# Prologue rescheduling: first group's normalised rows handed over chunk by chunk, query projection moved ahead of the second transposes and late modulation, and DMA and semaphore regrouping

A Trainium2 kernel in raw Bass, reviewed for correctness before it was run.

## The reference

~~~python
import numpy as np
import jax
import jax.numpy as jnp
def _softmax(x, axis=-1):
    return jax.nn.softmax(x, axis=axis)
def _gelu(x):
    return jax.nn.gelu(x, approximate=True)
def _silu(x):
    return jax.nn.silu(x)
def _sigmoid(x):
    return jax.nn.sigmoid(x)
def _layernorm(x, axis=-1, eps=1e-05):
    m = jnp.mean(x, axis=axis, keepdims=True)
    v = jnp.var(x, axis=axis, keepdims=True)
    return (x - m) / jnp.sqrt(v + eps)
def _scatter_add(tgt, idx, src, axis=0):
    return tgt.at[idx].add(src)
def _segment_sum(src, seg, n):
    return jax.ops.segment_sum(src, seg, n)
kernel_name = 'mk_adaln_d1_jaxref_r2_58bae6'
def setup_inputs(seed: int=0):
    np.random.seed(seed)
    _w = jnp.asarray
    def _L0_attn_setup():
        import jax, jax.numpy as jnp
        import numpy as np
        B, T, D, H = (4, 512, 512, 16)
        key = jax.random.key(seed)
        ks = jax.random.split(key, 7)
        x = jax.random.normal(ks[0], (B, T, D), dtype=jnp.float32)
        scale = 0.02
        Wq = jax.random.normal(ks[1], (D, D), dtype=jnp.float32) * scale
        Wk = jax.random.normal(ks[2], (D, D), dtype=jnp.float32) * scale
        Wv = jax.random.normal(ks[3], (D, D), dtype=jnp.float32) * scale
        bq = jax.random.normal(ks[4], (D,), dtype=jnp.float32) * scale
        bk = jax.random.normal(ks[5], (D,), dtype=jnp.float32) * scale
        bv = jax.random.normal(ks[6], (D,), dtype=jnp.float32) * scale
        temperature = jnp.ones((H, 1, 1), dtype=jnp.float32)
        return {'x': x, 'Wq': Wq, 'bq': bq, 'Wk': Wk, 'bk': bk, 'Wv': Wv, 'bv': bv, 'temperature': temperature}
    _L0_attn_in = _L0_attn_setup()
    def _L0_ffn_setup():
        import jax, jax.numpy as jnp
        import numpy as np
        CAPACITY_FACTOR = 0.5
        key = jax.random.key(seed)
        ks = jax.random.split(key, 5)
        B, S, D, F = (4, 2048, 512, 2048)
        scale_in = 1.0 / np.sqrt(D)
        scale_ff = 1.0 / np.sqrt(F)
        return {'hidden_states': jax.random.normal(ks[0], (B, S, D), dtype=jnp.float32), 'w_router': jax.random.normal(ks[1], (D,), dtype=jnp.float32) * scale_in, 'W1': jax.random.normal(ks[2], (D, F), dtype=jnp.float32) * scale_in, 'b1': jnp.zeros((F,), dtype=jnp.float32), 'W2': jax.random.normal(ks[3], (F, D), dtype=jnp.float32) * scale_ff, 'b2': jnp.zeros((D,), dtype=jnp.float32)}
    _L0_ffn_in = _L0_ffn_setup()
    _L0_c = _w((lambda *s: np.random.randn(*s).astype(np.float32) * 0.05)(8, 512))
    _L0_wmod = _w((lambda *s: np.random.randn(*s).astype(np.float32) * 0.05)(512, 6 * 512) * 512 ** (-0.5))
    _d = {'L0_attn_x': _L0_attn_in['x'], 'L0_attn_Wq': _L0_attn_in['Wq'], 'L0_attn_bq': _L0_attn_in['bq'], 'L0_attn_Wk': _L0_attn_in['Wk'], 'L0_attn_bk': _L0_attn_in['bk'], 'L0_attn_Wv': _L0_attn_in['Wv'], 'L0_attn_bv': _L0_attn_in['bv'], 'L0_attn_temperature': _L0_attn_in['temperature'], 'L0_ffn_w_router': _L0_ffn_in['w_router'], 'L0_ffn_W1': _L0_ffn_in['W1'], 'L0_ffn_b1': _L0_ffn_in['b1'], 'L0_ffn_W2': _L0_ffn_in['W2'], 'L0_ffn_b2': _L0_ffn_in['b2'], 'L0_c': _L0_c, 'L0_wmod': _L0_wmod}
    _x0 = _d['L0_attn_x']
    _d['L0_attn_x'] = jax.random.normal(jax.random.fold_in(jax.random.key(seed), 1), (8, 1024, 512), dtype=_x0.dtype)
    del _x0
    return _d
def reference(L0_attn_x, L0_attn_Wq, L0_attn_bq, L0_attn_Wk, L0_attn_bk, L0_attn_Wv, L0_attn_bv, L0_attn_temperature, L0_ffn_w_router, L0_ffn_W1, L0_ffn_b1, L0_ffn_W2, L0_ffn_b2, L0_c, L0_wmod):
    def _L0_attn_ref(x, Wq, bq, Wk, bk, Wv, bv, temperature):
        import jax, jax.numpy as jnp
        import numpy as np
        B, T, D, H = (4, 512, 512, 16)
        b, t, d = x.shape
        h = temperature.shape[0]
        dh = d // h
        q = (x @ Wq + bq).reshape(b, h, dh, t)
        k = (x @ Wk + bk).reshape(b, h, dh, t)
        v = (x @ Wv + bv).reshape(b, h, dh, t)
        attn = jnp.einsum('bhdt,bhds->bhts', k, v) * temperature
        attn = jax.nn.softmax(attn, axis=-1)
        out = jnp.einsum('bhdt,bhts->bhds', q, attn)
        return out.reshape(b, t, d)
    def _L0_ffn_ref(hidden_states, w_router, W1, b1, W2, b2):
        import jax, jax.numpy as jnp
        import numpy as np
        CAPACITY_FACTOR = 0.5
        B, S, D = hidden_states.shape
        k = int(S * CAPACITY_FACTOR)
        scores = jnp.einsum('bsd,d->bs', hidden_states, w_router)
        top_scores, top_idx = jax.lax.top_k(scores, k)
        weights = jax.nn.sigmoid(top_scores)
        selected = jnp.take_along_axis(hidden_states, top_idx[:, :, None], axis=1)
        h = jax.nn.gelu(jnp.einsum('bkd,df->bkf', selected, W1) + b1)
        processed = jnp.einsum('bkf,fd->bkd', h, W2) + b2
        update = weights[:, :, None] * processed
        def scatter_one(xb, ib, ub):
            return xb.at[ib].add(ub)
        output = jax.vmap(scatter_one)(hidden_states, top_idx, update)
        return output
    x = L0_attn_x
    mod = (_silu(L0_c) @ L0_wmod).reshape(L0_c.shape[0], 6, 1, -1)
    sa, ca, ga, sb, cb, gb = (mod[:, 0], mod[:, 1], mod[:, 2], mod[:, 3], mod[:, 4], mod[:, 5])
    ga = (2 * (ga >= 0) - 1) * jnp.maximum(jnp.abs(ga), 0.25)
    gb = (2 * (gb >= 0) - 1) * jnp.maximum(jnp.abs(gb), 0.25)
    h = _layernorm(x, axis=-1) * (1 + ca) + sa
    x = x + ga * _L0_attn_ref(h, L0_attn_Wq, L0_attn_bq, L0_attn_Wk, L0_attn_bk, L0_attn_Wv, L0_attn_bv, L0_attn_temperature)
    h = _layernorm(x, axis=-1) * (1 + cb) + sb
    x = x + gb * _L0_ffn_ref(h, L0_ffn_w_router, L0_ffn_W1, L0_ffn_b1, L0_ffn_W2, L0_ffn_b2)
    return x
_drawn_inputs = setup_inputs
def setup_inputs(seed=0):
    import zlib
    import numpy as np
    out = dict(_drawn_inputs(seed))
    spreads = {'L0_attn_temperature': (1.0, 0.6), 'L0_ffn_b1': (0.0, 0.8), 'L0_ffn_b2': (0.0, 0.711)}
    factors = {'L0_attn_Wq': 6.634,
     'L0_attn_bq': 8.0,
     'L0_attn_Wk': 7.442,
     'L0_attn_bk': 8.0,
     'L0_attn_Wv': 7.631,
     'L0_attn_bv': 8.0}
    for name, (base, spread) in spreads.items():
        noise = np.random.default_rng([zlib.crc32(name.encode()), seed]).standard_normal(out[name].shape)
        drawn = base * np.exp(spread * noise) if base else spread * noise
        out[name] = jnp.asarray(drawn.astype(out[name].dtype))
    for name, factor in factors.items():
        out[name] = (out[name] * factor).astype(out[name].dtype)
    return out
~~~

## The kernel before

This version passed the check below.

Parts that the change does not touch are left out, as marked.

~~~python
from contextlib import ExitStack
import concourse.bass as bass
from concourse import mybir
P = 128
B, T, D = 8, 1024, 512
H = 16
DH = D // H
F = 2048
KEEP = T // 2
CC = D // P
FC = F // P
HG = P // DH
TG = HG * DH * 2
SUBS = 2
PAIRS = SUBS * (T // P)
GB = T // TG
NG = B * GB
NQ = T // P
WS = 64.0
EPS = 1e-5
SLOTS = 3
PROBS = 8
BIG = 1.0e6
GATE_MIN = 0.25
TB = T // P
KT = KEEP // P
ALU = mybir.AluOpType
ACT = mybir.ActivationFunctionType
AX = mybir.AxisListType
# ... lines 30 to 33 left out
AHEAD = 2 * SUBS
class Ranks:
    def __init__(self, nc, ctx):
        def sb(name, shape, dt=F32):
            return ctx.enter_context(nc.sbuf_tensor(name, shape, dt))
        def sem(name):
            return ctx.enter_context(nc.semaphore(name))
# ... lines 41 to 63 left out
COUNTS = 3 * TB - 1
RANK_STEPS = 4
# ... lines 66 to 97 left out
def block_phases(nc, x, w_qkv, b_qkv, temperature, w_router, w_ffn, c, w_mod, out, h_rows, mod_rows, sel_rows, score_rows, r):
# ... lines 99 to 107 left out
    with ExitStack() as ctx:
        def sb(name, shape, dt):
            return ctx.enter_context(nc.sbuf_tensor(name, shape, dt))
        def pb(name, shape):
            return ctx.enter_context(nc.psum_tensor(name, shape, F32))
        def sem(name):
            return ctx.enter_context(nc.semaphore(name))
        W_LEN, H_LEN, S_LEN, KV_LEN = 2 * CC * D, 2 * CC * 2 * P, 2 * HG * 2 * D, 4 * D
# ... lines 116 to 212 left out
        ff2_pe = sem("ff2_pe")
        acc_out = sem("acc_out")
        s_gbb2 = sem("s_gbb2")
        y_gates = sem("y_gates")
        y_base = sem("y_base")
        y_done = sem("y_done")
        s_out = [sem(f"s_out{i}") for i in range(2)]
        s_c = sem("s_c")
        s_bk = sem("s_bk")
        s_in = sem("s_in")
        s_w = [sem(f"s_w{i}") for i in range(3)]
        s_wa = [sem(f"s_wa{i}") for i in range(CC)]
        s_wb = [sem(f"s_wb{i}") for i in range(CC)]
        s_x = [sem(f"s_x{i}") for i in range(4)]
        s_ga = sem("s_ga")
        s_rows = sem("s_rows")
        s_modst = sem("s_modst")
        s_stk = [[[sem(f"s_stk{k}{i}{s}") for s in range(SUBS)] for i in range(2)] for k in range(2)]
        s_st = [sem(f"s_st{i}") for i in range(2)]
# ... lines 232 to 291 left out
        LATE_MODS = ((2, 0), (5, 3), (4, 1), (3, 2))
        UNITS = 2 * PAIRS
        RING = UNITS + 1
        T_AT = 20
        LAG = 4
# ... lines 297 to 308 left out
        ALL_PAIRS = NG * PAIRS + LAG
        ALL_FREED = SLOTS + NG * RING
        LAST = B - 1
        KEPT_AT = (6, 9, 12, 14)
        ORDER = range(B)
        KEPT_FROM = (FC - CC, FC - CC - 1)
# ... lines 315 to 324 left out
        def _(sp):
            for i in range(2):
                sp.sem_inc(s_st[i], 16)
            def load_x(i, n):
                for h2 in range(2):
                    for t in range(2):
                        at = DH * (2 * h2 + t)
                        sp.dma_start(xt[i][at:at + DH], x_g[n, h2, t]).then_inc(s_x[i], 16)
            def stage_w(k, w):
                sp.dma_start(w_stage[k], w.rearrange("(c p) n -> p c n", p=P)).then_inc(s_w[k], 16)
            load_x(0, 0)
            for cc in range(CC):
                sp.dma_start(wa_stage[:, cc], w_mod[cc * P:(cc + 1) * P, 0:2 * D]).then_inc(s_wa[cc], 16)
            sp.dma_start(bk_stage, bk.partition_broadcast(P)).then_inc(s_bk, 16)
            sp.dma_start(temp_all[:], temperature.rearrange("h a b -> (h a b)").partition_broadcast(P)).then_inc(s_bk, 16)
            stage_w(0, Wk)
            load_x(1, 1)
            stage_w(1, Wv)
            sp.dma_start(v_bias[:], bv.partition_broadcast(P)).then_inc(s_in, 16)
            with nc.allow_non_contiguous_dma(reason="512 biases, once"):
                sp.dma_start(bq_col[:], bq.rearrange("(c p) -> p c", p=P)).then_inc(s_in, 16)
            stage_w(2, Wq)
            for cc in range(CC):
                sp.dma_start(wb_stage[cc], w_mod[cc * P:(cc + 1) * P, 2 * D:6 * D]).then_inc(s_wb[cc], 16)
            load_x(2, 2)
            sp.dma_start(router_row[:], w_router.partition_broadcast(P)).then_inc(s_in, 16)
            def replicate(m_par, k, split_count, heads=range(HG)):
                src, parts = ((k16, (0, 0, 1, 1)), (v16, (0, 1, 0, 1)))[k]
                sp.wait_ge(kv_split, split_count)
                for hq in heads:
                    for blk in range(P // DH):
                        sp.dma_start(stacks[m_par][DH * blk:DH * (blk + 1), k, hq, :],
                                     src[DH * hq:DH * (hq + 1), parts[blk], :]).then_inc(s_stk[k][m_par][hq // 2], 16)
            def store_rows(n, par):
                for h2 in range(2):
# ... lines 360 to 379 left out
            def load_scores(bat):
                sp.dma_start(r.srow[:], score_rows[bat].partition_broadcast(P)).then_inc(r.s_srow, 16)
            def load_kept(n):
                with nc.allow_non_contiguous_dma(reason="number and weight of 512 tokens"):
                    sp.wait_ge(r.s_sel, 16 * TB * (n + 1))
                    sp.dma_start(kept[:, n % 2], sel_b[n]).then_inc(s_kept[n % 2], 16)
            def load_weights(j):
# ... lines 387 to 391 left out
                if j >= 2:
                    sp.wait_ge(w_lo, j - 1)
                sp.dma_start(stage[:, j % 2], src).then_inc(s_stage[j], 16)
            def body(b, last):
                ahead = [number(b * GB + g + 3 if g + 3 < GB else ((b + 1) % B) * GB + (g + 3) % GB) for g in range(GB)]
                before = [number(b * GB + g - 1 if g >= 1 else ((b + B - 1) % B) * GB + GB - 1) for g in range(GB)]
                batch_before = number((b + B - 1) % B)
                for g in range(GB):
                    if g == 0:
                        sp.wait_ge(acc_free, b * (GB * SUBS) + 2)
                        sp.dma_start(rows[:, 0, :], mod_rows[b, 0].partition_broadcast(P)).then_inc(s_ga, 16)
                    if last and g == 0:
                        sp.wait_ge(s_sc, 16 * (B - 1))
# ... lines 405 to 423 left out
                    if g == 0:
                        for j in range(1, 4):
                            sp.dma_start(rows[:, j, :], mod_rows[b, j].partition_broadcast(P)).then_inc(s_rows, 16)
                    if g == 1:
                        store_scores(batch_before)
# ... lines 429 to 432 left out
            sp.wait_ge(pv_done, ALL_PAIRS)
            sp.dma_start(b2_row, b2.partition_broadcast(P)).then_inc(s_b, 16)
            sp.dma_start(gb_row[:, 0], mod_rows[0, 3].partition_broadcast(P)).then_inc(s_gb[0], 16)
            for j in range(4, 7):
                load_weights(j)
            for n in ORDER:
# ... lines 439 to 449 left out
                if n + 1 < B:
                    if n >= 1:
                        sp.wait_ge(s_gbb2, n)
                    sp.dma_start(gb_row[:, (n + 1) % 2], mod_rows[n + 1, 3].partition_broadcast(P)).then_inc(s_gb[(n + 1) % 2], 16)
            for i in range(2):
                sp.wait_ge(s_st[i], 128 * (NG // 2 + i) + 16)
# ... lines 456 to 459 left out
        def _(pe):
            def scores_of(b, g, p, h2):
                v = ring_at(p, h2)
                hq, i = 2 * (p // NQ) + h2, p % NQ
                pe.wait_ge(slot_free, freed(b, g, v))
                for half in range(2):
                    mm = nc.tensor.matmul(slot(g, v)[:, half * D:(half + 1) * D],
                                          stacks[g % 2][:, 0, hq, i * P:(i + 1) * P],
                                          stacks[g % 2][:, 1, hq, half * D:(half + 1) * D], start=True, stop=True)
                mm.then_inc(score_pe, 1)
            def kv_slice(par, kk, dst=pj[:]):
                w, p = (wk16, wv16)[kk // 2], kk % 2
                terms = [(cc, a, z) for cc in range(CC) for a, z in ((0, 0), (1, 0), (0, 1))]
                for t, (cc, a, z) in enumerate(terms):
                    mm = nc.tensor.matmul(dst, hT16[par][:, a, cc, p * P:(p + 1) * P], w[:, z, cc, :],
                                          start=(t == 0), stop=(t == len(terms) - 1))
                    if t in (3, 7):
                        yield
                mm.then_inc(kv_pe, 1)
            def q_slice(par, s, dst=pj[:]):
                for ci in range(2):
                    co = 2 * s + ci
                    terms = [(cc, a, z) for cc in range(CC) for a, z in ((0, 0), (1, 0), (0, 1))]
                    for t, (cc, a, z) in enumerate(terms):
# ... lines 484 to 488 left out
                mm.then_inc(q_pe, 1)
            def transposes(dst):
                for cc in range(CC):
                    for s in range(SUBS):
                        mm = nc.tensor.transpose(dst[:, (cc * SUBS + s) * P:(cc * SUBS + s + 1) * P],
                                                 xhat[:, s, cc * P:(cc + 1) * P], ident[:])
                mm.then_inc(t_pe, 1)
            def whole(piece):
                for _ in piece:
                    pass
# ... lines 499 to 512 left out
            def first_modulation(cc):
# ... lines 514 to 517 left out
                mm.then_inc(s_mod, 1)
            def late_modulation(cc):
                pe.wait_ge(s_wb[cc], 16)
                for i, (j, _) in enumerate(LATE_MODS):
                    mm = nc.tensor.matmul(late_ps[DH * i:DH * (i + 1), :], cT[:, cc, :], wb_stage[cc][:, (j - 2) * D:(j - 1) * D],
                                          start=(cc == 0), stop=(cc == CC - 1))
                mm.then_inc(s_mod, 1)
            def keys_or_values(kk):
                if kk % 2 == 0:
                    pe.wait_ge(s_wsplit, 2 + kk)
                whole(kv_slice(0, kk, kv_first[kk]))
            pe.wait_ge(s_ctc, 1)
            for cc in range(CC):
                first_modulation(cc)
            pe.wait_ge(s_first, 1)
            for k in range(2):
                mm = nc.tensor.transpose(first_t[:, k * P:(k + 1) * P], first_sb[:, k * P:(k + 1) * P], ident[:])
            mm.then_inc(s_ct, 1)
            pe.wait_ge(s_xhat, 1)
            transposes(sc[:, 2, :])
            pe.wait_ge(acc_free, 1)
            for s in range(SUBS):
                for _ in range(2):
                    nc.tensor.matmul(acc[:], ident[:], xhat[:, s, :], start=True, stop=True)
            pe.wait_ge(s_ht, 1)
            for kk in range(4):
                keys_or_values(kk)
            late_modulation(0)
            late_modulation(1)
            pe.wait_ge(t_evac, 1)
            pe.wait_ge(s_xhat, 2)
            transposes(sc[:, 2, :])
            late_modulation(2)
            late_modulation(3)
            pe.wait_ge(kv_evac, 4)
            pe.wait_ge(s_wsplit, 6)
            whole(q_slice(0, 0, q_first[0]))
            whole(q_slice(0, 1, q_first[1]))
            pe.wait_ge(s_table, 1)
            pe.wait_ge(qn_done, 1)
            products(NQ)
            def transpose_kept(n, cc, dst):
                if cc == 0:
                    pe.wait_ge(s_gh[n % 2], 16 * KT * (n // 2 + 1))
                for kt in range(KT):
                    mm = nc.tensor.transpose(dst[:, kt * P:(kt + 1) * P], hs[n % 2][:, kt, cc * P:(cc + 1) * P], ident[:])
                mm.then_inc(ft_pe, 1)
            def body(b, last):
                for g in range(GB):
                    n4 = b * (GB * 4) + 4 * (g + 1)
# ... lines 568 to 570 left out
                    for p in range(PAIRS):
# ... lines 572 to 588 left out
                        elif p < 12:
                            if p % 3 == 0:
                                if p == 0:
                                    pe.wait_ge(s_ht, b * GB + g + 2)
                                    pe.wait_ge(q_evac, n2)
                                else:
                                    pe.wait_ge(kv_evac, n4 + p // 3)
                                piece = kv_slice(nxt, p // 3)
                                next(piece)
# ... lines 598 to 601 left out
                        elif p % 2 == 0:
                            if p == 12:
                                pe.wait_ge(kv_evac, n4 + 4)
                            else:
                                pe.wait_ge(q_evac, n2 + 1)
# ... lines 607 to 610 left out
                        if 2 * p + 2 == T_AT and not (last and g >= GB - 2):
                            pe.wait_ge(s_xhat, b * GB + g + 3)
                            pe.wait_ge(slot_free, freed(b, g, T_AT))
                            transposes(slot(g, T_AT))
# ... lines 615 to 664 left out
        def _(act):
# ... lines 666 to 668 left out
            act.wait_ge(s_ct, 1)
            nc.scalar.activation(c_exp[:], pj[:, 0:CC * B].rearrange("p (c b) -> p c b", c=CC), ACT.Exp, scale=-1.0).then_inc(s_ce, 1)
            act.wait_ge(s_mod, CC)
            nc.scalar.activation(first_sb[:], first_ps, ACT.Identity).then_inc(s_first, 1)
            act.wait_ge(s_bk, 2 * 16)
            for hq in range(HG):
                part = slice(DH * hq, DH * (hq + 1))
                a = nc.scalar.activation(temp_col[part], temp_all[part].rearrange("p (g q) -> p q g", q=HG)[:, hq], ACT.Identity)
            a.then_inc(s_temp, 1)
            def evac_kv(g, kk, count, free, src=pj[:]):
                act.wait_ge(kv_pe, count)
                if free is not None:
                    act.wait_ge(kv_split, free)
                nc.scalar.activation(kv32[kk % 2][:], src, ACT.Identity,
                                     scale=tempw_col[:, g:g + 1] if kk < 2 else 1.0 / WS).then_inc(kv_evac, 1)
            def evac_t(src, count):
                act.wait_ge(t_pe, count)
                for cc in range(CC):
                    a = nc.scalar.activation(hT32[:, cc, :].rearrange("q (t h d) -> q h t d", t=2, h=HG),
                                             src[:, cc * 2 * P:(cc + 1) * 2 * P].rearrange("q (h t d) -> q h t d", t=2, h=HG),
                                             ACT.Identity, bias=mod_now[:, CC + cc:CC + cc + 1], scale=mod_now[:, cc:cc + 1])
                return a
            def evac_q(par, s, count, src=pj[:]):
                act.wait_ge(q_pe, count)
                for ci in range(2):
                    cc = 2 * s + ci
                    a = nc.scalar.activation(qT[par][:, cc, :], src[:, ci * 2 * P:(ci + 1) * 2 * P], ACT.Identity,
                                             bias=bq_col[:, cc:cc + 1], scale=1.0 / WS)
                a.then_inc(q_evac, 1)
            def exp_unit(b, g, p, h2, entries=1):
                u = 2 * p + h2
                act.wait_ge(max_done, unit_no(b, g, u))
                if h2 == 0:
                    act.wait_ge(pv_done, pair_no(b, g, p))
                nc.scalar.activation(probs[:, u % PROBS, :], slot(g, ring_at(p, h2)), ACT.Exp,
                                     bias=nmax[:, u % PROBS:u % PROBS + 1],
                                     accum_out=rsum[:, (u // 4) % 2, u % 4:u % 4 + 1]).then_inc(slot_free, entries)
            act.wait_ge(s_now, 1)
            evac_t(sc[:, 2, :], 1).then_inc(t_evac, 1)
            act.wait_ge(s_bias, 2)
            for kk in range(2):
                evac_kv(0, kk, kk + 1, None, kv_first[kk])
            act.wait_ge(s_w[2], 16)
            act.wait_ge(s_wsplit, 4)
            nc.scalar.activation(wq16[:, 0], w_stage[2], ACT.Identity, scale=WS).then_inc(s_wsplit, 1)
            act.wait_ge(kv_split, 4)
            for blk in range(P // DH):
                act.dma_start(stacks[0][DH * blk:DH * (blk + 1), 1, 0, :], v16[0:DH, blk % 2, :]).then_inc(s_stk[1][0][0], 16)
            act.wait_ge(s_ht, 1)
            evac_t(sc[:, 2, :], 2).then_inc(t_evac, 1)
            act.wait_ge(s_mod, 2 * CC)
            act.wait_ge(s_one, 2)
            nc.scalar.activation(mod_b, late_ps, ACT.Identity, bias=one_row[:, 0:1]).then_inc(s_modc, 1)
            act.wait_ge(s_in, 3 * 16)
            for i in range(2):
                evac_q(0, i, i + 1, q_first[i])
            nc.scalar.activation(warm[:], warm[:], ACT.Identity).then_inc(slot_free, SLOTS - 1)
            def high_part(j):
                k = j // 2
                act.wait_ge(s_stage[j], 16)
                if j % 2 == 0:
                    dst = w1_16[:, 0, :, k * D:(k + 1) * D]
                else:
                    dst = w2_16[:, 0, 4 * k:4 * (k + 1), :]
                nc.scalar.activation(dst, stage[:, j % 2], ACT.Identity, scale=WS).then_inc(w_hi, 1)
            def kept_high(n, cc, src):
                act.wait_ge(ft_pe, nth(n, CC, cc + 1))
                nc.scalar.activation(fT16[n % 2][0][:, cc, :], src, ACT.Identity).then_inc(ft_hi, 1)
            def body(b, last):
                for g in range(GB):
# ... lines 739 to 741 left out
                    for p in range(PAIRS):
# ... lines 743 to 761 left out
                        if 2 * p + 2 == T_AT and not no_entry:
                            if g == 2:
                                nc.scalar.activation(mod_now[:], mod_table[:, b + 1, :], ACT.Identity).then_inc(s_now, 1)
                                act.wait_ge(s_now, b + 2)
                            act.wait_ge(s_ht, b * GB + g + 2)
                            evac_t(slot(g, T_AT), b * GB + g + 3).then_inc(slot_free, 1)
            with act.Fori(0, B - 1) as b:
                body(b, False)
# ... lines 770 to 774 left out
            HIGH_AT = {2: 3, 4: 4, 6: 5, 7: 6, 9: 7}
# ... lines 776 to 792 left out
        def _(dve):
# ... lines 794 to 804 left out
            nc.vector.memset(qn[:], 0.0).then_inc(qn_done, 1)
            nc.vector.memset(acc[:], 0.0).then_inc(acc_free, 1)
            dve.wait_ge(s_ce, 1)
            nc.vector.tensor_scalar(c_exp[:], c_exp[:], 1.0, None, ALU.add).then_inc(s_v, 1)
            dve.wait_ge(s_v, 1)
            nc.vector.reciprocal(c_exp[:], c_exp[:]).then_inc(s_v, 1)
            dve.wait_ge(s_v, 2)
            nc.vector.tensor_tensor(cT[:, :, 0:B], pj[:, 0:CC * B].rearrange("p (c b) -> p c b", c=CC), c_exp[:], ALU.mult).then_inc(s_ctc, 1)
            def wait_alone(s, count):
                dve.wait_ge(s, count)
# ... lines 815 to 840 left out
            def split_w(k, w16):
                dve.wait_ge(s_w[k], 16)
                nc.vector.tensor_scalar(w16[:, 0], w_stage[k], WS, None, ALU.mult).then_inc(s_wsplit, 1)
                dve.wait_ge(s_wsplit, 2 * k + 1)
                nc.vector.scalar_tensor_tensor(out=w16[:, 1], in0=w_stage[k], scalar=WS, in1=w16[:, 0],
                                               op0=ALU.mult, op1=ALU.subtract).then_inc(s_wsplit, 1)
            split_w(0, wk16)
            dve.wait_ge(s_temp, 1)
            nc.vector.tensor_scalar(tempw_col[:], temp_col[:], 1.0 / WS, None, ALU.mult).then_inc(s_bias, 1)
            for g in range(GB):
                last = nc.vector.tensor_scalar(k_bias[:, g, :], bk_stage, temp_col[:, g:g + 1], None, ALU.mult)
            last.then_inc(s_bias, 1)
            dve.wait_ge(s_xhat, 1)
            for s in range(SUBS):
                stats_of_x(1, s, 64)
            aggregate(2)
            dve.wait_ge(s_ht, 1)
            split_w(1, wv16)
            dve.wait_ge(s_in, 3 * 16)
            for kk in (2, 3):
                dve.wait_ge(kv_split, kk - 1)
                dve.wait_ge(kv_pe, kk + 1)
                dve.wait_ge(kv_evac, kk)
                nc.vector.scalar_tensor_tensor(out=kv32[kk % 2], in0=kv_first[kk], scalar=1.0 / WS, in1=v_bias[:],
                                               op0=ALU.mult, op1=ALU.add).then_inc(kv_evac, 1)
                dve.wait_ge(kv_evac, kk + 1)
                part = v16[:, :, (kk - 2) * D:(kk - 1) * D]
                nc.vector.tensor_copy(part[:, 0], kv32[kk % 2]).then_inc(v_hi, 1)
                dve.wait_ge(v_hi, kk - 1)
                dve.wait_ge(kv_split, kk)
                nc.vector.tensor_tensor(part[:, 1], kv32[kk % 2], part[:, 0], ALU.subtract).then_inc(kv_split, 1)
            dve.wait_ge(s_wsplit, 5)
            nc.vector.scalar_tensor_tensor(out=wq16[:, 1], in0=w_stage[2], scalar=WS, in1=wq16[:, 0],
                                           op0=ALU.mult, op1=ALU.subtract).then_inc(s_wsplit, 1)
            def row_max(b, g, p, h2):
                u = 2 * p + h2
                dve.wait_ge(score_pe, unit_no(b, g, u))
                nc.vector.tensor_reduce(nmax[:, u % PROBS:u % PROBS + 1], slot(g, ring_at(p, h2)), AX.X, ALU.max,
                                        negate=True).then_inc(max_done, 1)
            dve.wait_ge(s_wsplit, 6)
            dve.wait_ge(s_modc, 1)
            gates = mod_b[0:2 * DH]
            nc.vector.tensor_scalar(sign, gates, 0.0, 2.0, ALU.is_ge, ALU.mult).then_inc(s_v, 1)
            nc.vector.scalar_tensor_tensor(out=size, in0=gates, scalar=-1.0, in1=gates, op0=ALU.mult, op1=ALU.max).then_inc(s_v, 1)
            dve.wait_ge(s_v, 4)
            nc.vector.tensor_scalar(sign, sign, -1.0, None, ALU.add).then_inc(s_v, 1)
            dve.wait_ge(s_v, 5)
            nc.vector.scalar_tensor_tensor(out=gates, in0=size, scalar=GATE_MIN, in1=sign,
                                           op0=ALU.max, op1=ALU.mult).then_inc(s_modv, 1)
            def dot_router(s, b, g):
                nc.vector.scalar_tensor_tensor(out=dot_out[:, s], in0=hbuf[:, (g + 1) % 2, s, :], scalar=1.0, in1=router_row[:],
                                               op0=ALU.mult, op1=ALU.mult,
                                               accum_out=scores[:, bass.ds(b * (2 * GB) + 2 * g + s + SUBS, 1)]).then_inc(s_dot, 1)
            def gated(b, g, s):
                dve.wait_ge(pv_done, pair_no(b, g, s * NQ + NQ - 1) + LAG)
                if g == 0 and s == 0:
                    dve.wait_ge(s_ga, b * 16 + 16)
                nc.vector.tensor_tensor(x2[g % 2][:, s, :], acc[:], rows[:, 0, :], ALU.mult).then_inc(acc_free, 1)
            def stats_of_x2(b, g, s):
                dve.wait_ge(x2_done, b * GB + g + 1)
# ... lines 901 to 906 left out
            def q_over_sums(b, g, quad):
# ... lines 908 to 914 left out
                at = (i // CC) * P + s * 2 * DH
                nc.vector.tensor_tensor(
                    qn[:, par], qT[g % 2][:, i % CC:i % CC + 2, at:at + 2 * DH].rearrange("p c (h j) -> p c h j", j=DH),
                    rinv[:, par, :].rearrange("p (c h) -> p c h", c=2).unsqueeze(3).broadcast_to([P, 2, 2, DH]),
                    ALU.mult).then_inc(qn_done, 1)
            dve.wait_ge(s_xhat, 2)
            for s in range(SUBS):
                stats_of_x(2, s, 64)
            aggregate(3)
            dve.wait_ge(r.s_const, 2)
            nc.vector.tensor_copy(r.tokens[:, :, 0], r.tok_i[:]).then_inc(s_tok, 1)
            def weights(part, count):
                dve.wait_ge(s_exps, count)
                nc.vector.tensor_scalar(r.e_neg[:, part], r.e_neg[:, part], 1.0, None, ALU.add).then_inc(s_tok, 1)
                dve.wait_ge(s_tok, 2 * count)
                nc.vector.reciprocal(r.tokens[:, part, 1], r.e_neg[:, part]).then_inc(s_tok, 1)
            def low_part(j):
                k = j // 2
                dve.wait_ge(w_hi, j + 1)
# ... lines 934 to 937 left out
                nc.vector.scalar_tensor_tensor(out=lo, in0=stage[:, j % 2], scalar=WS, in1=hi, op0=ALU.mult,
                                               op1=ALU.subtract).then_inc(w_lo, 1)
            def numbers(n):
                dve.wait_ge(s_kept[n % 2], 16 * (n // 2 + 1))
                nc.vector.tensor_copy(kept_i[:, n % 2], kept[:, n % 2, :, 0]).then_inc(s_ids, 1)
            def kept_low(n, cc, src):
                dve.wait_ge(ft_hi, nth(n, CC, cc + 1))
                nc.vector.tensor_tensor(fT16[n % 2][1][:, cc, :], src, fT16[n % 2][0][:, cc, :], ALU.subtract).then_inc(ft_lo, 1)
            def rank_first(g, p):
                if g == 0 and p == 6:
# ... lines 948 to 968 left out
            def body(b, last):
                for g in range(GB):
                    load = not (last and g >= GB - 3)
                    end = last and g == GB - 1
                    for p in range(PAIRS):
# ... lines 974 to 991 left out
                        if (p == 9 or p == 13) and load:
                            if p == 9:
                                dve.wait_ge(s_xhat, b * GB + g + 3)
                            stats_of_x((g + 3) % 4, (p - 9) // 4, b * 64 + 64 * ((g + 3) // 4 + 1))
                        if p == 14 and load:
# ... lines 997 to 1024 left out
            def update_parts(n):
# ... lines 1026 to 1030 left out
                dve.wait_ge(s_gb[par], 16 * (n // 2 + 1))
                nc.vector.tensor_tensor(gb_b2[:], gb_row[:, par], b2_row, ALU.mult).then_inc(s_gbb2, 1)
                for kt in range(KT):
                    nc.vector.tensor_scalar(y[par][:, kt, :], gb_row[:, par], kept[:, par, kt, 1:2], None, ALU.mult).then_inc(y_gates, 1)
                dve.wait_ge(s_gbb2, n + 1)
                dve.wait_ge(s_gbs[par], 16 * KT * (n // 2 + 1))
                for kt in range(KT):
                    nc.vector.scalar_tensor_tensor(out=bs[par][:, kt, :], in0=gb_b2[:], scalar=kept[:, par, kt, 1:2],
                                                   in1=bs[par][:, kt, :], op0=ALU.mult, op1=ALU.add).then_inc(y_base, 1)
            def update_scaled(n, kt):
                par = n % 2
                dve.wait_ge(ff2_pe, nth(n, KT, kt + 1))
                dve.wait_ge(y_gates, nth(n, KT, kt + 1))
                nc.vector.scalar_tensor_tensor(out=y[par][:, kt, :], in0=ff2[kt], scalar=1.0 / WS, in1=y[par][:, kt, :],
                                               op0=ALU.mult, op1=ALU.mult).then_inc(acc_out, 1)
            def update_added(n, kt):
                par = n % 2
# ... lines 1048 to 1050 left out
            LOW_AT = {2: 2, 4: 3, 5: 4, 7: 5, 9: 6, 10: 7}
            TILES_AT = {0: (0, 1), 1: (2, 3), 2: (4,), 3: (5, 6), 4: (7,)}
            for n in ORDER:
                for f in range(FC):
# ... lines 1055 to 1057 left out
                    dve.wait_ge(g_hi, q + 1)
                    nc.vector.tensor_tensor(g16[:, q % 3, 1, :], g32[:, f % 2, :], g16[:, q % 3, 0, :], ALU.subtract).then_inc(g_split, 1)
                    if n and f == 1:
                        for kt in range(KT):
# ... lines 1062 to 1098 left out
        def _(pool):
            nc.gpsimd.memset(ident[:], 0.0).then_inc(s_id, 1)
            pool.wait_ge(s_id, 1)
            nc.gpsimd.affine_select(out=ident[:], in_=ident[:], compare_op=ALU.not_equal, fill=1.0, base=0,
                                    pattern=[[-1, P]], channel_multiplier=1).then_inc(s_id, 1)
            pool.wait_ge(s_const, 2)
            nc.gpsimd.memset(scores[:], 0.0)
            nc.gpsimd.memset(r.earlier[:], 1.0).then_inc(r.s_const, 1)
            pool.wait_ge(r.s_const, 1)
            for j in range(P // DH):
                h2, t = j // 2, j % 2
# ... lines 1110 to 1114 left out
            last.then_inc(r.s_const, 1)
            pool.wait_ge(r.s_const, 2)
            nc.gpsimd.memset(rows[:], 0.0)
            nc.gpsimd.memset(x2[1][:], 0.0)
            nc.gpsimd.memset(xt[3][:], 0.0).then_inc(s_zero, 1)
            def wait_alone(s, count):
                pool.wait_ge(s, count)
                pool.sem_inc(s_idle, 1)
            def normed(dst, src, mv, var, nmean, rstd, s_agg, s_var, s_r, s_out, count):
                wait_alone(s_agg, count)
                nc.gpsimd.tensor_scalar(nmean[:], mv[:, :, 0], -1.0, None, ALU.mult)
                nc.gpsimd.tensor_scalar(var[:], mv[:, :, 1], EPS, None, ALU.add).then_inc(s_var, 1)
                pool.wait_ge(s_var, count)
                nc.gpsimd.tensor_tensor(rstd[:], var[:], minus_half[:], ALU.pow).then_inc(s_r, 1)
                wait_alone(s_r, count)
                for s in range(SUBS):
                    last = nc.gpsimd.tensor_scalar(dst[:, s, :], src[:, s, :], nmean[:, s:s + 1], rstd[:, s:s + 1], ALU.add, ALU.mult)
                last.then_inc(s_out, 1)
            def split_hT(par, count, evacuated):
                wait_alone(*evacuated)
                nc.gpsimd.tensor_scalar(hT16[par][:, 0], hT32[:], 1.0, 1.0, ALU.mult, ALU.mult).then_inc(s_hi, 1)
                pool.wait_ge(s_hi, count)
                nc.gpsimd.tensor_tensor(hT16[par][:, 1], hT32[:], hT16[par][:, 0], ALU.subtract).then_inc(s_ht, 1)
            def split_kv(g, kk, count, own):
                dst = (k16, v16)[kk // 2][:, :, (kk % 2) * D:(kk % 2 + 1) * D]
                row = k_bias[:, g, :] if kk < 2 else v_bias[:]
                pool.wait_ge(kv_evac, count)
                nc.gpsimd.tensor_tensor(kv32[kk % 2][:], kv32[kk % 2][:], row, ALU.add).then_inc(kv_bias, 1)
                wait_alone(kv_bias, own)
                nc.gpsimd.tensor_scalar(dst[:, 0], kv32[kk % 2][:], 1.0, 1.0, ALU.mult, ALU.mult).then_inc(kv_hi, 1)
                pool.wait_ge(kv_hi, own)
                nc.gpsimd.tensor_tensor(dst[:, 1], kv32[kk % 2][:], dst[:, 0], ALU.subtract).then_inc(kv_split, 1)
            def normed_x(i, count):
                normed(xhat, xt[i], mv1, var1, nmean1, rstd1, s_agg1, s_var1, s_r1, s_xhat, count)
            normed_x(0, 1)
            split_hT(0, 1, (t_evac, 1))
            pool.wait_ge(s_bias, 2)
            for kk in range(2):
                split_kv(0, kk, kk + 1, kk + 1)
            pool.wait_ge(t_pe, 1)
            normed_x(1, 2)
            split_hT(1, 2, (t_evac, 2))
            def residual(b, g):
                x2_b = x2[(g + 1) % 2]
                pool.wait_ge(acc_free, b * (GB * SUBS) + g * SUBS + 2)
                nc.gpsimd.tensor_tensor(x2_b[:], x2_b[:], xt[(g + 3) % 4][:], ALU.add).then_inc(x2_done, 1)
            def normed_before(b, g):
                par = (g + 1) % 2
                pool.wait_ge(s_st[par], b * (128 * GB // 2) + 128 * (g // 2) + 16)
                normed(hbuf[:, par], x2[par], mv2, var2, nmean2, rstd2, s_agg2, s_var2, s_r2, s_xh2, b * GB + g + 1)
            def times_row(dst, a, row, op, done):
                nc.gpsimd.tensor_tensor(dst, a, rows[:, row:row + 1, :].broadcast_to([P, SUBS, D]), op).then_inc(s_hm, 1)
                pool.wait_ge(s_hm, done)
            def h_times(b, g):
                h = hbuf[:, (g + 1) % 2]
                if g == 1:
                    pool.wait_ge(s_rows, b * 48 + 48)
                pool.wait_ge(s_xh2, b * GB + g + 1)
                times_row(h, h, 1, ALU.mult, b * (3 * GB) + 3 * g + 1)
            def h_plus(b, g):
# ... lines 1175 to 1179 left out
            def base_plus(b, g):
                par = (g + 1) % 2
                nc.gpsimd.tensor_tensor(base[:, par], base[:, par], x2[par][:], ALU.add).then_inc(post_done, 1)
            def behind_qn(b, g, j):
                wait_alone(qn_done, b * (GB * PAIRS // 2) + g * (PAIRS // 2) + j + 2)
            pool.wait_ge(s_modst, 4 * 16)
            for k in range(2):
                pool.wait_ge(s_stk[k][0][1], 128)
            def gather_h(n, src):
                par = n % 2
                wait_alone(s_ids, n + 1)
                for kt in range(KT):
                    nc.gpsimd.indirect_dma_start(hs[par][:, kt, :], None, src,
                                                 bass.IndirectOffsetOnAxis(kept_i[:, par, kt:kt + 1], 0)).then_inc(s_gh[par], 16)
            def gather_base(par, src):
                for kt in range(KT):
                    nc.gpsimd.indirect_dma_start(bs[par][:, kt, :], None, src,
                                                 bass.IndirectOffsetOnAxis(kept_i[:, par, kt:kt + 1], 0)).then_inc(s_gbs[par], 16)
            def body(b, last):
                for g in range(GB):
# ... lines 1200 to 1205 left out
                    if prep:
                        pool.wait_ge(t_pe, b * GB + g + 2)
                        normed_x((g + 2) % 4, n3)
                    behind_qn(b, g, 1)
# ... lines 1210 to 1272 left out
def bass_adaln_block(nc, x, Wq, bq, Wk, bk, Wv, bv, temperature, w_router, W1, b1, W2, b2, c, wmod, out):
    h_rows = nc.dram_tensor("h_rows", (B * T, D), F32, kind="Internal").ap()
    mod_rows = nc.dram_tensor("mod_rows", (B, 4, D), F32, kind="Internal").ap()
    sel_rows = nc.dram_tensor("sel_rows", (B * KEEP, 2), F32, kind="Internal").ap()
    score_rows = nc.dram_tensor("score_rows", (B, T), F32, kind="Internal").ap()
# ... lines 1278 to 1281 left out
_INS = ['L0_attn_x', 'L0_attn_Wq', 'L0_attn_bq', 'L0_attn_Wk', 'L0_attn_bk', 'L0_attn_Wv', 'L0_attn_bv', 'L0_attn_temperature',
        'L0_ffn_w_router', 'L0_ffn_W1', 'L0_ffn_b1', 'L0_ffn_W2', 'L0_ffn_b2', 'L0_c', 'L0_wmod']
def kernel(**inputs):
# ... lines 1285 to 1290 left out
    for name in _INS:
        a = _np.ascontiguousarray(inputs[name])
        arrays[f"in_{name}"] = a
        args.append(nc.dram_tensor(f"in_{name}", a.shape, _mybir.dt.from_np(a.dtype), kind="ExternalInput").ap())
    args.append(nc.dram_tensor("out_0", (B, T, D), F32, kind="ExternalOutput").ap())
# ... lines 1296 to 1299 left out
~~~

## The change

The change shortens the start of the kernel, before the pipelined loop. The first group's transposed rows go from ACT through Pool to PE in four column chunks, so the first key projection can start before the whole split is done. The query projection and its evacuation move ahead of the second group's transposes and the late modulation, and the low half of Wq is made between the two value pieces. Input loads are reordered so weights arrive sooner, and the router row gets its own semaphore so that nothing early waits for it.

~~~diff
--- before.py
+++ after.py
@@ -218,8 +218,12 @@
         y_done = sem("y_done")
         s_out = [sem(f"s_out{i}") for i in range(2)]
         s_c = sem("s_c")
         s_bk = sem("s_bk")
+        s_rt = sem("s_rt")
+        t_part = sem("t_part")
+        h_hi = sem("h_hi")
+        h_part = sem("h_part")
         s_in = sem("s_in")
         s_w = [sem(f"s_w{i}") for i in range(3)]
         s_wa = [sem(f"s_wa{i}") for i in range(CC)]
         s_wb = [sem(f"s_wb{i}") for i in range(CC)]
@@ -334,21 +338,21 @@
                 sp.dma_start(w_stage[k], w.rearrange("(c p) n -> p c n", p=P)).then_inc(s_w[k], 16)
             load_x(0, 0)
             for cc in range(CC):
                 sp.dma_start(wa_stage[:, cc], w_mod[cc * P:(cc + 1) * P, 0:2 * D]).then_inc(s_wa[cc], 16)
+            stage_w(0, Wk)
             sp.dma_start(bk_stage, bk.partition_broadcast(P)).then_inc(s_bk, 16)
             sp.dma_start(temp_all[:], temperature.rearrange("h a b -> (h a b)").partition_broadcast(P)).then_inc(s_bk, 16)
-            stage_w(0, Wk)
             load_x(1, 1)
             stage_w(1, Wv)
+            stage_w(2, Wq)
             sp.dma_start(v_bias[:], bv.partition_broadcast(P)).then_inc(s_in, 16)
             with nc.allow_non_contiguous_dma(reason="512 biases, once"):
                 sp.dma_start(bq_col[:], bq.rearrange("(c p) -> p c", p=P)).then_inc(s_in, 16)
-            stage_w(2, Wq)
             for cc in range(CC):
                 sp.dma_start(wb_stage[cc], w_mod[cc * P:(cc + 1) * P, 2 * D:6 * D]).then_inc(s_wb[cc], 16)
             load_x(2, 2)
-            sp.dma_start(router_row[:], w_router.partition_broadcast(P)).then_inc(s_in, 16)
+            sp.dma_start(router_row[:], w_router.partition_broadcast(P)).then_inc(s_rt, 16)
             def replicate(m_par, k, split_count, heads=range(HG)):
                 src, parts = ((k16, (0, 0, 1, 1)), (v16, (0, 1, 0, 1)))[k]
                 sp.wait_ge(kv_split, split_count)
                 for hq in heads:
@@ -466,12 +470,14 @@
                     mm = nc.tensor.matmul(slot(g, v)[:, half * D:(half + 1) * D],
                                           stacks[g % 2][:, 0, hq, i * P:(i + 1) * P],
                                           stacks[g % 2][:, 1, hq, half * D:(half + 1) * D], start=True, stop=True)
                 mm.then_inc(score_pe, 1)
-            def kv_slice(par, kk, dst=pj[:]):
+            def kv_slice(par, kk, dst=pj[:], parts=False):
                 w, p = (wk16, wv16)[kk // 2], kk % 2
                 terms = [(cc, a, z) for cc in range(CC) for a, z in ((0, 0), (1, 0), (0, 1))]
                 for t, (cc, a, z) in enumerate(terms):
+                    if parts and t % 3 == 0:
+                        pe.wait_ge(h_part, cc + 1)
                     mm = nc.tensor.matmul(dst, hT16[par][:, a, cc, p * P:(p + 1) * P], w[:, z, cc, :],
                                           start=(t == 0), stop=(t == len(terms) - 1))
                     if t in (3, 7):
                         yield
@@ -524,9 +530,9 @@
                 mm.then_inc(s_mod, 1)
             def keys_or_values(kk):
                 if kk % 2 == 0:
                     pe.wait_ge(s_wsplit, 2 + kk)
-                whole(kv_slice(0, kk, kv_first[kk]))
+                whole(kv_slice(0, kk, kv_first[kk], kk == 0))
             pe.wait_ge(s_ctc, 1)
             for cc in range(CC):
                 first_modulation(cc)
             pe.wait_ge(s_first, 1)
@@ -536,26 +542,23 @@
             pe.wait_ge(s_xhat, 1)
             transposes(sc[:, 2, :])
             pe.wait_ge(acc_free, 1)
             for s in range(SUBS):
-                for _ in range(2):
-                    nc.tensor.matmul(acc[:], ident[:], xhat[:, s, :], start=True, stop=True)
-            pe.wait_ge(s_ht, 1)
+                nc.tensor.matmul(acc[:], ident[:], xhat[:, s, :], start=True, stop=True)
             for kk in range(4):
                 keys_or_values(kk)
-            late_modulation(0)
-            late_modulation(1)
-            pe.wait_ge(t_evac, 1)
-            pe.wait_ge(s_xhat, 2)
-            transposes(sc[:, 2, :])
-            late_modulation(2)
-            late_modulation(3)
-            pe.wait_ge(kv_evac, 4)
+            pe.wait_ge(kv_evac, 2)
             pe.wait_ge(s_wsplit, 6)
             whole(q_slice(0, 0, q_first[0]))
             whole(q_slice(0, 1, q_first[1]))
+            pe.wait_ge(t_part, CC)
+            pe.wait_ge(s_xhat, 2)
+            transposes(sc[:, 2, :])
+            for cc in range(CC):
+                late_modulation(cc)
             pe.wait_ge(s_table, 1)
             pe.wait_ge(qn_done, 1)
+            pe.wait_ge(kv_evac, 4)
             products(NQ)
             def transpose_kept(n, cc, dst):
                 if cc == 0:
                     pe.wait_ge(s_gh[n % 2], 16 * KT * (n // 2 + 1))
@@ -680,14 +683,16 @@
                 if free is not None:
                     act.wait_ge(kv_split, free)
                 nc.scalar.activation(kv32[kk % 2][:], src, ACT.Identity,
                                      scale=tempw_col[:, g:g + 1] if kk < 2 else 1.0 / WS).then_inc(kv_evac, 1)
-            def evac_t(src, count):
+            def evac_t(src, count, parts=False):
                 act.wait_ge(t_pe, count)
                 for cc in range(CC):
                     a = nc.scalar.activation(hT32[:, cc, :].rearrange("q (t h d) -> q h t d", t=2, h=HG),
                                              src[:, cc * 2 * P:(cc + 1) * 2 * P].rearrange("q (h t d) -> q h t d", t=2, h=HG),
                                              ACT.Identity, bias=mod_now[:, CC + cc:CC + cc + 1], scale=mod_now[:, cc:cc + 1])
+                    if parts:
+                        a.then_inc(t_part, 1)
                 return a
             def evac_q(par, s, count, src=pj[:]):
                 act.wait_ge(q_pe, count)
                 for ci in range(2):
@@ -703,9 +708,9 @@
                 nc.scalar.activation(probs[:, u % PROBS, :], slot(g, ring_at(p, h2)), ACT.Exp,
                                      bias=nmax[:, u % PROBS:u % PROBS + 1],
                                      accum_out=rsum[:, (u // 4) % 2, u % 4:u % 4 + 1]).then_inc(slot_free, entries)
             act.wait_ge(s_now, 1)
-            evac_t(sc[:, 2, :], 1).then_inc(t_evac, 1)
+            evac_t(sc[:, 2, :], 1, parts=True)
             act.wait_ge(s_bias, 2)
             for kk in range(2):
                 evac_kv(0, kk, kk + 1, None, kv_first[kk])
             act.wait_ge(s_w[2], 16)
@@ -713,16 +718,16 @@
             nc.scalar.activation(wq16[:, 0], w_stage[2], ACT.Identity, scale=WS).then_inc(s_wsplit, 1)
             act.wait_ge(kv_split, 4)
             for blk in range(P // DH):
                 act.dma_start(stacks[0][DH * blk:DH * (blk + 1), 1, 0, :], v16[0:DH, blk % 2, :]).then_inc(s_stk[1][0][0], 16)
+            act.wait_ge(s_in, 2 * 16)
+            for i in range(2):
+                evac_q(0, i, i + 1, q_first[i])
             act.wait_ge(s_ht, 1)
             evac_t(sc[:, 2, :], 2).then_inc(t_evac, 1)
             act.wait_ge(s_mod, 2 * CC)
             act.wait_ge(s_one, 2)
             nc.scalar.activation(mod_b, late_ps, ACT.Identity, bias=one_row[:, 0:1]).then_inc(s_modc, 1)
-            act.wait_ge(s_in, 3 * 16)
-            for i in range(2):
-                evac_q(0, i, i + 1, q_first[i])
             nc.scalar.activation(warm[:], warm[:], ACT.Identity).then_inc(slot_free, SLOTS - 1)
             def high_part(j):
                 k = j // 2
                 act.wait_ge(s_stage[j], 16)
@@ -855,10 +860,10 @@
                 stats_of_x(1, s, 64)
             aggregate(2)
             dve.wait_ge(s_ht, 1)
             split_w(1, wv16)
-            dve.wait_ge(s_in, 3 * 16)
-            for kk in (2, 3):
+            dve.wait_ge(s_in, 2 * 16)
+            def value_piece(kk):
                 dve.wait_ge(kv_split, kk - 1)
                 dve.wait_ge(kv_pe, kk + 1)
                 dve.wait_ge(kv_evac, kk)
                 nc.vector.scalar_tensor_tensor(out=kv32[kk % 2], in0=kv_first[kk], scalar=1.0 / WS, in1=v_bias[:],
@@ -868,11 +873,13 @@
                 nc.vector.tensor_copy(part[:, 0], kv32[kk % 2]).then_inc(v_hi, 1)
                 dve.wait_ge(v_hi, kk - 1)
                 dve.wait_ge(kv_split, kk)
                 nc.vector.tensor_tensor(part[:, 1], kv32[kk % 2], part[:, 0], ALU.subtract).then_inc(kv_split, 1)
+            value_piece(2)
             dve.wait_ge(s_wsplit, 5)
             nc.vector.scalar_tensor_tensor(out=wq16[:, 1], in0=w_stage[2], scalar=WS, in1=wq16[:, 0],
                                            op0=ALU.mult, op1=ALU.subtract).then_inc(s_wsplit, 1)
+            value_piece(3)
             def row_max(b, g, p, h2):
                 u = 2 * p + h2
                 dve.wait_ge(score_pe, unit_no(b, g, u))
                 nc.vector.tensor_reduce(nmax[:, u % PROBS:u % PROBS + 1], slot(g, ring_at(p, h2)), AX.X, ALU.max,
@@ -920,8 +927,9 @@
             dve.wait_ge(s_xhat, 2)
             for s in range(SUBS):
                 stats_of_x(2, s, 64)
             aggregate(3)
+            dve.wait_ge(s_rt, 16)
             dve.wait_ge(r.s_const, 2)
             nc.vector.tensor_copy(r.tokens[:, :, 0], r.tok_i[:]).then_inc(s_tok, 1)
             def weights(part, count):
                 dve.wait_ge(s_exps, count)
@@ -1146,15 +1154,22 @@
                 nc.gpsimd.tensor_tensor(dst[:, 1], kv32[kk % 2][:], dst[:, 0], ALU.subtract).then_inc(kv_split, 1)
             def normed_x(i, count):
                 normed(xhat, xt[i], mv1, var1, nmean1, rstd1, s_agg1, s_var1, s_r1, s_xhat, count)
             normed_x(0, 1)
-            split_hT(0, 1, (t_evac, 1))
+            for cc in range(CC):
+                pool.wait_ge(t_part, cc + 1)
+                nc.gpsimd.tensor_scalar(hT16[0][:, 0, cc], hT32[:, cc], 1.0, 1.0, ALU.mult, ALU.mult).then_inc(h_hi, 1)
+                pool.wait_ge(h_hi, cc + 1)
+                nc.gpsimd.tensor_tensor(hT16[0][:, 1, cc], hT32[:, cc], hT16[0][:, 0, cc], ALU.subtract).then_inc(h_part, 1)
+            wait_alone(h_part, CC)
+            pool.sem_inc(s_hi, 1)
+            pool.sem_inc(s_ht, 1)
             pool.wait_ge(s_bias, 2)
             for kk in range(2):
                 split_kv(0, kk, kk + 1, kk + 1)
             pool.wait_ge(t_pe, 1)
             normed_x(1, 2)
-            split_hT(1, 2, (t_evac, 2))
+            split_hT(1, 2, (t_evac, 1))
             def residual(b, g):
                 x2_b = x2[(g + 1) % 2]
                 pool.wait_ge(acc_free, b * (GB * SUBS) + g * SUBS + 2)
                 nc.gpsimd.tensor_tensor(x2_b[:], x2_b[:], xt[(g + 3) % 4][:], ALU.add).then_inc(x2_done, 1)
~~~

## The check

The check is the build for the chip, then a run in the instruction-level simulator with its race detector on. The run must end, and the outputs must be finite and agree with the reference within bounds. The ways it can end:

A. it passes
B. a data race: two accesses to the same memory (SBUF, PSUM or DRAM) that nothing orders, a PSUM bank conflict among them
C. a semaphore race: a wait that different increments can meet, or an increment or clear that is not ordered with a wait and can change what the wait sees
D. deadlock or hang: instructions wait on each other for ever, whether the build finds the cycle, the simulator stops, or the run times out
E. NaN or inf turns up in an output or on the way
F. wrong values: finite, but they differ from the reference by more than the check allows
G. a read of memory that was never written or still holds another tile's data, or an access out of bounds
H. the build refuses the kernel: no space, an operand or instruction that the hardware rules do not allow, or a check of the builder such as low-precision accumulation
I. the chip stops the program with an error

## The review, before the run

**Chunked hand-over of hT.** ACT's `evac_t(sc[:, 2, :], 1, parts=True)` raises `t_part` once per `cc`, 4 in all. Pool waits `t_part >= cc + 1`, writes the high part, waits `h_hi >= cc + 1`, then subtracts and raises `h_part`. PE waits `h_part >= cc + 1` at `t % 3 == 0`, which is the first of the three terms of each `cc`. Both halves of the chunk are complete by then. Slices 1 to 3 and the query slices follow on PE with all four chunks seen.

**Counters kept in step.** `split_hT(0, ...)` used to give `s_hi` and `s_ht` one each. Pool now does `wait_alone(h_part, CC)` and then two `sem_inc`s. The increment is a sequencer operation, but it follows a wait for completion, so it is a valid release. `split_hT(1, 2, ...)` still finds `s_hi` going 1 to 2. `t_evac` now rises once, and its one visible user waits for 1. ACT's second `evac_t` overwrites `hT32` only after `s_ht >= 1`.

**sc[:, 2, :].** The second transposes wait `t_part >= CC`, so all four ACT reads are done. Safe.

**xhat.** The warm-up matmuls read it after `t_pe` rises. Pool rewrites it only after `split_kv` saw `kv_evac` 2, which needs `kv_pe` 2, behind those matmuls on PE. Safe.

**s_in and s_rt.** `s_in` now has two DMAs, and both visible waits are `2 * 16`. `router_row` is read by `dot_router` on DVE, after `s_rt >= 16`. Safe.

**Deadlock walk.**
- PE runs kv 0–3, then needs `kv_evac` 2 (ACT) and `s_wsplit` 6.
- `s_wsplit` 6 comes from DVE after `value_piece(2)`, which needs `kv_pe` 3 and `kv_split` 2 (Pool), and after ACT's `s_wsplit` 5. None of these needs a query slice.
- `value_piece(3)` needs `kv_pe` 4, `kv_evac` 3 and `kv_split` 3, and gives `kv_split` 4.
- ACT waits `kv_split` 4, then `q_pe` 1 and 2, then `t_pe` 2.
- PE reaches those transposes after `s_xhat` 2. Pool gives that from `aggregate(2)`, which stands earlier on DVE.
- Pool's `t_evac` 1 and DVE's `s_modc` come last. There is no cycle.

**Value pieces.** `kv32[0]` and `kv32[1]` are guarded by `kv_split` 1 and 2. The new Wq step between the pieces touches neither `kv32` nor `v16`.

**Least trusted: PSUM and staging aliases in the omitted lines.** The query slices now wait `kv_evac >= 2` instead of 4. That is right if `q_first` uses the banks of `kv_first[0]` and `[1]`. It would race with DVE's reads if `q_first` used `[2]` or `[3]`. The full `kv_evac` 4 is kept before `products(NQ)`, which fits the first reading.

ACT now reads `late_ps` after `evac_q`, so `q_evac` 2 no longer implies that `late_ps` is free. If `late_ps` is `pj`, the first `kv_slice` in the body needs another order. The scores of pair 0 very likely come first and wait on `slot_free`. That wait should need the `SLOTS - 1` increments from `warm`, which still follow the `mod_b` activation. `evac_q` also no longer follows the late modulation, so `qT[0]` must not share bytes with `wb_stage`. Nothing shown suggests that it does.

**PSUM banks in flight.** The late modulation already overlapped `kv_first` evacuation, and ACT's `late_ps` read already overlapped the query slices. Their banks must therefore be disjoint, and the new order adds no visible pairing.

**Numerics.** The arithmetic, the three-term products and the rounding are unchanged. Fewer warm-up matmuls only alter a scratch result in `acc`. The four extra semaphores look affordable.

Chances: A 0.80, B 0.10, C 0.02, D 0.04, E 0.005, F 0.015, G 0.005, H 0.01, I 0.005.

Forecast: A

## The result

The version passed the check. It also gave the right result on a Trainium2 chip.

## An earlier try

An earlier version of this change deadlocked:

~~~text
DeadlockException: Deadlock detected!
simulate(): machine quiescent with 7 timeline(s) still parked — deadlock:
  core 0 I-11933: parked on SemWait { wait: SyncWait { sync_type: semaphore, id: 207, ant_name: Some("s_hi"), wait_mode: sem_ge_imm, wait_value: Some(2), wait_reg: None }, receive_overhead_ns: 35 }
  core 0 I-11936: parked on DeviceAcquire { device: Engine { engine: Pool, component: WAIT_STAGE }, role: OTHER, parts: DeviceParts { mask: 65535, mode: 0 } }
  core 0 I-13340: parked on SemWait { wait: SyncWait { sync_type: semaphore, id: 222, ant_name: Some("acc_free"), wait_mode: sem_ge_reg, wait_value: None, wait_reg: Some("SP_tmp_129") }, receive_overhead_ns: 0 }
  core 0 I-13383: parked on SemWait { wait: SyncWait { sync_type: semaphore, id: 208, ant_name: Some("s_ht"), wait_mode: sem_ge_reg, wait_value: None, wait_reg: Some("PE_tmp_976") }, receive_overhead_ns: 12 }
  core 0 I-7238: parked on SemWait { wait: SyncWait { sync_type: semaphore, id: 217, ant_name: Some("max_done"), wait_mode: sem_ge_reg, wait_value: None, wait_reg: Some("Activation_tmp_7234") }, receive_overhead_ns: 4 }
[cut]
~~~

From that version to this one:

~~~diff
--- before.py
+++ after.py
@@ -1155,18 +1155,19 @@
             def normed_x(i, count):
                 normed(xhat, xt[i], mv1, var1, nmean1, rstd1, s_agg1, s_var1, s_r1, s_xhat, count)
             normed_x(0, 1)
             for cc in range(CC):
                 pool.wait_ge(t_part, cc + 1)
                 nc.gpsimd.tensor_scalar(hT16[0][:, 0, cc], hT32[:, cc], 1.0, 1.0, ALU.mult, ALU.mult).then_inc(h_hi, 1)
                 pool.wait_ge(h_hi, cc + 1)
                 nc.gpsimd.tensor_tensor(hT16[0][:, 1, cc], hT32[:, cc], hT16[0][:, 0, cc], ALU.subtract).then_inc(h_part, 1)
             wait_alone(h_part, CC)
+            pool.sem_inc(s_hi, 1)
             pool.sem_inc(s_ht, 1)
             pool.wait_ge(s_bias, 2)
             for kk in range(2):
                 split_kv(0, kk, kk + 1, kk + 1)
             pool.wait_ge(t_pe, 1)
             normed_x(1, 2)
             split_hT(1, 2, (t_evac, 1))
             def residual(b, g):
                 x2_b = x2[(g + 1) % 2]
~~~

## Which parts matter

Each of these was run through the same check:

- the change without its part at lines 875 to 1156 (from `def row_max(b, g, p, h2):`) of the kernel before: deadlocked ("DeadlockException: Deadlock detected! / simulate(): machine quiescent with 42 timeline(s) still parked — deadlock: /   core 0 I-11875: parked on SemWait { wait: SyncWait { sync_type: semaphore, id: 206, ant_name: Some("t_evac"), wait_mode: sem_ge_imm, wait_value: Some(1), wait_reg: None }, receive_overhead_ns: 8 }")

## Why

As far as the printed code shows, the change holds because every counter still reaches the values that its waits ask for, and each early start waits for the data it uses.

**`s_hi`, decided by the earlier try.** The four-chunk loop on Pool raises `h_hi` and `h_part`, not `s_hi`. After it, `split_hT(1, 2, (t_evac, 1))` raises `s_hi` once and then does `pool.wait_ge(s_hi, count)` with `count` 2.

Without `pool.sem_inc(s_hi, 1)` the semaphore stops at 1. In the code shown, `s_hi` is otherwise raised only inside `split_hT`, so further increments stand behind the parked wait on Pool. The log shows that wait: `s_hi`, `wait_value: Some(2)`. The second `s_ht` increment belongs to the subtract behind it, which fits PE parked on `s_ht`. The values in the register waits are not printed. One added line separates that version from the passing one.

**`t_evac`, supported by the left-out part.** `t_evac` now rises once in the prologue, after ACT's second `evac_t`. The run without lines 875 to 1156 restores `split_hT(0, 1, (t_evac, 1))` on Pool, and its log shows a wait for `t_evac` 1.

In code order, ACT raises `t_evac` only after `act.wait_ge(s_ht, 1)`, and Pool raises `s_ht` only after its `t_evac` wait. That is a cycle. The same run also lacks every `h_part` increment, which PE needs before its first key product, and `value_piece(3)`. It therefore does not isolate one cause.

**Chunk data.** ACT raises `t_part` per chunk, Pool raises `h_part` after the low half, and PE waits `pe.wait_ge(h_part, cc + 1)` before the first of the chunk's three terms. Later slices follow on PE. Raising PE's signal with the high half instead would let PE read an unfinished low half (not run).

**`sc[:, 2, :]`.** PE's second transposes wait `pe.wait_ge(t_part, CC)`, so ACT's four reads are over. Keeping the old `t_evac` 1 there would deadlock: ACT raises it only after `t_pe` 2, which those transposes give (not run).

**Value pieces and Wq.** On DVE, `value_piece(2)` precedes the low half of Wq, and `value_piece(3)` follows it. ACT's high half of Wq, which gives `s_wsplit` 5, stands before `act.wait_ge(kv_split, 4)`. In the opposite order ACT would wait for `value_piece(3)`, which stands behind DVE's `s_wsplit` 5 wait (not run).

**`q_first` banks.** PE waits for `s_wsplit` 6. DVE gives this after `value_piece(2)` has passed `dve.wait_ge(kv_evac, kk + 1)`, that is `kv_evac` 3. So only `kv_first[3]` can still be unread when the query products start. The race detector passed, but the bank layout is in omitted lines.

**`s_in` and `s_rt`.** Two DMAs now raise `s_in`, and both waits shown are `2 * 16`. The Trainium skill's page "DMA: Bandwidth & Descriptors" says that DMAs in flight on one semaphore can fill each other's count. Lowering the wait to 32 with the router load still on `s_in` would not have proved that both biases had landed (not run).

The evidence does not settle where `late_ps`, `q_first` and `wb_stage` lie, nor the effect of the DMA order or the removed warm-up products taken alone.

## On a chip

The version gave the right result on a Trainium2 chip, but the number of runs is not shown, so rare timings stay open. The Trainium skill's page "PSUM — Partial Sum Buffer" says that two engines in one bank and quadrant at once raise an error and can give wrong data; whether the new overlap of query products and value evacuation keeps to separate banks rests on omitted lines and the detector's pass.

## The review in hindsight

The forecast was right. The step that decided it was "Counters kept in step": the review saw that the replaced `split_hT(0, ...)` had given `s_hi` and `s_ht` one each, that the two `sem_inc`s restore both, and that "`split_hT(1, 2, ...)` still finds `s_hi` going 1 to 2". That is exactly the line whose absence deadlocked the earlier try. It also counted `t_evac` as rising once. The removed first rise fits the log of the run with a part left out, though that run lacks other parts too.

There are three real flaws. The review said the early query slices "would race with DVE's reads if `q_first` used `[2]` or `[3]`". The `[2]` half is wrong: PE also waits for `s_wsplit` 6, which DVE raises after `value_piece(2)` has waited for `kv_evac` 3. Only `[3]` was open.

It also said fewer warm-up matmuls "alter a scratch result in `acc`". Each removed matmul repeated its neighbour with `start=True`, so the final value in `acc` is the same.

And it said that "the new order adds no visible pairing". PE's query products can now overlap DVE's read of `kv_first[3]`, and PE's second transposes and late modulation can overlap ACT's reads of `q_first`. Before, PE waited for `kv_evac` 4 ahead of the query slices, and the transposes and late modulation stood ahead of them too. Whether these pairs share a bank is in omitted lines.

## What to carry to other kernels

When a helper call is replaced by inline steps with new semaphores, list every semaphore the helper raised and restore each one that a later call waits on by absolute count, after a wait for the completion of the work it stands for, as `wait_alone(h_part, CC)` does here. A signal used only inside the helper counts too: here the missing increment was the helper's own `s_hi`. When an event is removed from a counter, move the waiters of that event to the signal that replaces it and renumber the later waiters, on all engines together; the run that kept the old Pool code parked on `t_evac` 1, though it lacked other parts of the change too.
